# A change to a kernel

A Trainium2 kernel in raw Bass. Each change is traced through the code before it is run; then its result is given, and at the end why.

## The inputs

From the reference program:

~~~python
kernel_name = 'mk_sandwich_d2_jaxref_r8_ec12b3'
~~~

The reference program's inputs, by name, type and shape:

~~~text
L0_attn_x: float32 [4, 512, 256]
L0_attn_rms_w: float32 [256]
L0_attn_wq: float32 [256, 256]
L0_attn_bq: float32 [256]
L0_attn_wk: float32 [256, 256]
L0_attn_bk: float32 [256]
L0_attn_wv: float32 [256, 256]
L0_attn_bv: float32 [256]
L0_attn_wo: float32 [256, 256]
L0_attn_bo: float32 [256]
L0_ffn_Wg: float32 [256, 8]
L0_ffn_w1: float32 [8, 256, 1024]
L0_ffn_w2: float32 [8, 1024, 256]
L1_attn_W_qkv: float32 [768, 256]
L1_attn_W_proj: float32 [256, 256]
L1_ffn_gate_w: float32 [8, 256]
L1_ffn_w_gate: float32 [8, 128, 256]
L1_ffn_w_up: float32 [8, 128, 256]
L1_ffn_w_down: float32 [8, 256, 128]
L1_ffn_sh_gate: float32 [256, 256]
L1_ffn_sh_up: float32 [256, 256]
L1_ffn_sh_down: float32 [256, 256]
L1_ffn_se_gate_w: float32 [1, 256]
~~~

## The kernel

This version passes the check below. Parts that the changes do not touch are left out, as marked.

~~~python
from contextlib import ExitStack
import numpy as np
import concourse.bass as bass
from concourse import mybir
F32 = mybir.dt.float32
BF16 = mybir.dt.bfloat16
F32R = mybir.dt.float32r
I32 = mybir.dt.int32
U32 = mybir.dt.uint32
ALU = mybir.AluOpType
ACT = mybir.ActivationFunctionType
AX_X = mybir.AxisListType.X
P = 128
BATCH, SEQ, D = 4, 512, 256
HEADS, HD = 16, 16
KC = D // P
# ... lines 17 to 31 left out
E1, H1 = 8, 128
HB = E1 + 2
def held(eng, gate, on, value):
    eng.wait_ge(on, value)
    eng.sem_inc(gate, 1)
class Joining:
    def __init__(self, nc, ctx, keep, tag, then_stats=True, shift=None):
        self.nc, self.keep, self.then_stats, self.shift = nc, keep, then_stats, shift
        sb = lambda n, shape: ctx.enter_context(nc.sbuf_tensor(f"{tag}_{n}", shape, F32))
        sem = lambda n: ctx.enter_context(nc.semaphore(f"{tag}_{n}"))
# ... lines 42 to 86 left out
    def add(self, dve, k, n0):
# ... lines 88 to 92 left out
        dve.sem_inc(self.joined, 1)
# ... lines 94 to 195 left out
    last = BATCH - 1
# ... lines 197 to 226 left out
def attention_phase(nc, keep, w, layer, route, w1=None, w2=None, early=None, stacks=None, wide=None):
    wide = wide or []
# ... lines 229 to 238 left out
    ident, identb, mask_q, minus_half = keep["ident"], keep["identb"], keep["mask_q"], keep["minus_half"]
    ORDER = project_order(rope)
    SHARED = TILE_HEADS // HPG
    FILL, FIRST, FINAL, FILLS_AT, DONE_AT = misc_plan(rope, Q_TILES)
    held_sems = []
    with ExitStack() as ctx:
        def sb(name, shape, dt=F32):
            return ctx.enter_context(nc.sbuf_tensor(f"a{layer}_{name}", shape, dt))
        def psum(name, shape, dt=F32):
            return ctx.enter_context(nc.psum_tensor(f"a{layer}_{name}", shape, dt))
        def sem(name):
            held_sems.append(nc.alloc_semaphore(name=f"a{layer}_{name}"))
            return held_sems[-1]
# ... lines 252 to 254 left out
        identr = sb("identr", [P, P], F32R)
# ... lines 256 to 297 left out
        if rope:
# ... lines 299 to 307 left out
            before, ones = sb("before", [P, P], BF16), sb("ones", [P, P], BF16)
# ... lines 309 to 312 left out
            route_consts, ry_ready, chain = sem("route_consts"), sem("ry_ready"), sem("chain")
# ... lines 314 to 342 left out
        def _(sp):
# ... lines 344 to 388 left out
            for T in range(STEPS):
                b, g = divmod(T, GROUPS)
                if wide and g == 0:
                    if b > 0:
                        sp.wait_ge(wide_lo, b * len(wide))
# ... lines 394 to 413 left out
        def _(pool):
            def normalise(b, i):
# ... lines 416 to 422 left out
                nc.gpsimd.tensor_scalar(tile(sub, n), tile(x, n), mean[:, n:n + 1],
                                        (rin if rope else rstd)[:, n:n + 1], ALU.subtract, ALU.mult).then_inc(y_ready, 1)
# ... lines 425 to 434 left out
            def lower(b, which):
                pool.wait_ge(hi_done, b * 2 + which + 1)
                nc.gpsimd.tensor_tensor(lo[which][:, :], part[which][:, 0, :], hi[which][:, :].bitcast(F32),
                                        ALU.subtract).then_inc(pieces, 1)
# ... lines 439 to 443 left out
            def join(b, i):
# ... lines 445 to 447 left out
                nc.gpsimd.tensor_scalar(tile(sub, n), tile(sub, n), moments[:, 0, i, 0:1], inv[:, i:i + 1],
                                        ALU.subtract, ALU.mult).then_inc(normed, 1)
                pool.wait_ge(normed, n + 1)
                nc.gpsimd.tensor_tensor(tile(x, n), tile(x, n), tile(sub, n), ALU.add).then_inc(joined, 1)
            def first_root(which):
                pool.wait_ge(n_var_ready, which + 1)
                nc.gpsimd.tensor_tensor((rstd, rin)[which][:, TPB:TILES], n_var[:, TPB:TILES],
                                        minus_half[:, :].to_broadcast([P, TILES - TPB]), ALU.pow).then_inc(n_root, 1)
# ... lines 456 to 466 left out
            def first_lower(n):
                pool.wait_ge(first_hi, n + 1)
                cols = (slice(None), n // 2, slice(n % 2 * SEQ, (n % 2 + 1) * SEQ))
                nc.gpsimd.tensor_tensor(w1["lo"][cols], w1["raw"][cols], w1["hi"][cols].bitcast(F32),
                                        ALU.subtract).then_inc(first_lo, 1)
# ... lines 472 to 512 left out
            for T in range(STEPS + 2):
                b, g = divmod(T, GROUPS)
                for s in range(MAXES):
# ... lines 516 to 551 left out
                    if wide and g == 2 and s in (4, 6) and b < BATCH:
                        n = s // 2 - 2
                        pool.wait_ge(wide_hi, b * len(wide) + n + 1)
                        nc.gpsimd.tensor_tensor(wide_cols(wide[n][2], b), wide_raw[n][:, :, :],
                                                wide_cols(wide[n][1], b).bitcast(F32), ALU.subtract).then_inc(wide_lo, 1)
# ... lines 557 to 566 left out
        def _(act):
            def y_evac(b, c):
# ... lines 569 to 572 left out
                else:
                    nc.scalar.copy(y_t[:, c, :], bank(name)[:, :]).then_inc(free(name), 1)
            def buffer_free(b, j):
                need(act, pieces_out[j % 2], 32 * (b * PT // 2 + j // 2))
            def upper(b, which):
                act.wait_ge(turned, b * 2 + which + 1)
                buffer_free(b, which)
                nc.scalar.copy(hi[which][:, :], part[which][:, 0, :]).then_inc(hi_done, 1)
            def upper_evac(b, j):
# ... lines 582 to 584 left out
                nc.scalar.copy(hi[at % 2][:, :], bank(name)[:, :]).then_inc(hi_done, 1)
# ... lines 586 to 592 left out
            def less_evac(t, n):
                name = ("nm", t, n)
                filled(act, name)
                nc.scalar.copy(q_less[:, n, :], bank(name)[:, :]).then_inc(free(name), 1)
            def o_evac(b, c):
# ... lines 598 to 602 left out
                else:
                    nc.scalar.copy(o_t[:, c, :], bank(name)[:, :]).then_inc(free(name), 1)
# ... lines 605 to 610 left out
            def route_evac(b, c):
# ... lines 612 to 615 left out
                nc.scalar.copy(ry_t[:, c, :], bank(name)[:, :]).then_inc(free(name), 1)
# ... lines 617 to 622 left out
            def evac(name):
                kind, b, n = name
# ... lines 625 to 642 left out
            def clear_stack(i):
                nc.scalar.copy(k_st[i][:, :, :], level(0, k_st[i][:, :, :])).then_inc(cleared_rows, 1)
                nc.scalar.copy(q_st[i][:, :, :], level(0, q_st[i][:, :, :])).then_inc(q_zeroed, 1)
                act.wait_ge(cleared_rows, i + 1)
                for h in range(HPG):
                    base = h % PER_TILE * SLOT
                    rows = k_st[i][base:base + SLOT, h, :]
                    nc.scalar.copy(rows, keep["level"][base:base + SLOT, 1:2].to_broadcast([SLOT, SEQ])).then_inc(ones_in, 1)
            if not rope:
                clear_stack(0)
                nc.scalar.copy(nm[:, :, :, :], level(0, nm[:, :, :, :])).then_inc(v_zeroed, 1)
                for b in range(2):
                    for i in range(TPB):
                        nc.scalar.copy(v[:, b, i, :, HD:VW], level(0, v[:, b, i, :, HD:VW])).then_inc(v_zeroed, 1)
# ... lines 657 to 678 left out
            else:
                act.wait_ge(keep["early_in"]["bias_v"], 16)
                act.wait_ge(keep["early_in"]["bias_o"], 16)
                for rows in (slice(0, VW), slice(VW, 2 * VW)):
                    nc.scalar.copy(bias_rows[rows, :], bias_o[rows, :]).then_inc(bias_put, 1)
            for T in range(STEPS + 2):
                b, g = divmod(T, GROUPS)
                for s in range(MAXES):
# ... lines 687 to 699 left out
                    if s == 6 and 0 <= T - 2 < STEPS:
# ... lines 701 to 703 left out
                        nc.scalar.copy(pv_sb[:, :], ps_pv[:, :]).then_inc(pv_copied, 1)
                    if rope and (T, s) in ((13, 6), (14, 6)):
                        route_exp(T - 13)
                    if rope and (T, s) in ((10, 5), (10, 8), (11, 5), (11, 9)):
# ... lines 708 to 710 left out
                        nc.scalar.copy(w1["hi"][cols], w1["raw"][cols]).then_inc(first_hi, 1)
# ... lines 712 to 716 left out
                    if wide and g == 1 and s in (3, 6) and b < BATCH:
                        n = s // 3 - 1
                        act.wait_ge(wide_in, 32 * (b + 1))
                        nc.scalar.copy(wide_cols(wide[n][1], b), wide_raw[n][:, :, :]).then_inc(wide_hi, 1)
# ... lines 721 to 731 left out
        def _(pe):
            def mask(ps, at):
                return nc.tensor.matmul(ps[:, at:at + P], identb[:, :], mask_q[:, :], start=False, stop=True,
                                        skip_group_check=True)
            def max_unit(t, k):
# ... lines 737 to 739 left out
                for h, i, at in max_work(k):
                    wd = (i + 1) * P
                    last = nc.tensor.matmul(ps[:, at:at + wd], q_st[t % STACKS][:, h // PER_TILE, i * P:wd],
                                            k_st[t % STACKS][:, h, 0:wd], start=True, stop=(k < 10),
                                            skip_group_check=True)
# ... lines 745 to 747 left out
            def prob_unit(t, k):
# ... lines 749 to 753 left out
                for h, j, at in prob_work(k):
                    wd = SEQ - j * P
                    last = nc.tensor.matmul(ps[:, at:at + wd], k_st[t % STACKS][:, h, j * P:(j + 1) * P],
                                            q_less[:, h // PER_TILE, j * P:SEQ], start=True, stop=True,
                                            skip_group_check=True)
                last.then_inc(b_full, 1)
            def less(t, n):
# ... lines 761 to 765 left out
                for i in range(TPB):
                    nc.tensor.matmul(ps[:, i * P:(i + 1) * P], nm[:, n, i, :], identr[:, :], start=(i == 0), stop=False,
                                     skip_group_check=True)
                nc.tensor.matmul(ps[:, :], identr[:, :], q_st[t % STACKS][:, n, :], start=False, stop=True,
                                 skip_group_check=True).then_inc(m_full[FILL[name][0]], 1)
# ... lines 771 to 786 left out
            def fill(name, half):
                kind, b, n = name
# ... lines 789 to 915 left out
        def _(dve):
            def first_rows():
                for i in range(TPB):
                    nc.vector.tensor_scalar(tile(sub, i), tile(x, i), mean[:, i:i + 1], (rin if rope else rstd)[:, i:i + 1],
                                            ALU.subtract, ALU.mult).then_inc(y_first, 1)
            def small_constants():
                nc.vector.tensor_copy(identr[:, :], ident[:, :]).then_inc(identr_ready, 1)
# ... lines 923 to 925 left out
            def rotate(b, j):
# ... lines 927 to 933 left out
                dve.sem_inc(rotated, 1)
# ... lines 935 to 938 left out
            def lower_first():
                dve.wait_ge(hi_done, 2)
                dve.wait_ge(pieces, 1)
                nc.vector.tensor_tensor(lo[1][:, :], part[1][:, 0, :], hi[1][:, :].bitcast(F32),
                                        ALU.subtract).then_inc(pieces, 1)
            def lower_evac(b, j):
                name, at = ("pr", b, j), ORDER.index(j)
                dve.wait_ge(hi_done, b * PT + at + 1)
                nc.vector.tensor_tensor(lo[at % 2][:, :], bank(name)[:, :], hi[at % 2][:, :].bitcast(F32),
                                        ALU.subtract).then_inc(free(name), 1)
                dve.wait_ge(free(name), FILL[name][1] + 1)
                dve.sem_inc(pieces, 1)
# ... lines 951 to 990 left out
            def o_norm(t):
# ... lines 992 to 997 left out
                nc.vector.tensor_tensor(
                    sub[:, b * TPB:(b + 1) * TPB, g * HPG * HD:(g + 1) * HPG * HD].rearrange("p i (h d) -> p i h d", d=HD),
                    ps[:, :, :, 0:HD],
                    rsum[:, :, :].unsqueeze(3).to_broadcast([P, TPB, HPG, HD]), ALU.mult).then_inc(free(name), 1)
# ... lines 1002 to 1042 left out
            def after(ins):
                links[0] += 1
                ins.then_inc(chain, 1)
                dve.wait_ge(chain, links[0])
# ... lines 1047 to 1056 left out
            def choose_at(b):
                at = slice(b * TPB, (b + 1) * TPB)
                peak = top[:, at, 0:1]
                nc.vector.tensor_tensor(ex_in[:, at, 0:E0], logits[:, at, :], peak.to_broadcast([P, TPB, E0]),
                                        ALU.subtract).then_inc(to_exp, 1)
                nc.vector.tensor_tensor(ex_in[:, at, E0:E0 + 2], top[:, at, 0:2], peak.to_broadcast([P, TPB, 2]),
                                        ALU.subtract).then_inc(to_exp, 1)
# ... lines 1064 to 1067 left out
            def count(b):
# ... lines 1069 to 1078 left out
                dve.sem_inc(hot_ready, 1)
# ... lines 1080 to 1162 left out
            def evac(name):
                kind, b, n = name
# ... lines 1165 to 1221 left out
            for T in range(STEPS + 2):
                b, g = divmod(T, GROUPS)
                for s in range(MAXES):
# ... lines 1225 to 1238 left out
                    if rope and (T, s) == (1, 9):
                        dve.wait_ge(bias_put, 2)
                        nc.vector.tensor_tensor(bias_rows[VW:2 * VW, :], bias_o[VW:2 * VW, :],
                                                bias_rows[VW:2 * VW, :].bitcast(F32), ALU.subtract).then_inc(bias_split, 1)
# ... lines 1243 to 1311 left out
def setup_phase(nc, keep, x_in, early, stacks, w):
    x, ident, identb = keep["x"], keep["ident"], keep["identb"]
    with ExitStack() as ctx:
# ... lines 1315 to 1332 left out
        def _(act):
# ... lines 1334 to 1336 left out
            for i in (0, 2):
                act.wait_ge(rows_zeroed[i], 1)
                for h in range(HPG):
                    rows = slice(h * 32, h * 32 + 32)
                    nc.scalar.copy(k_st[i][rows, h, :], keep["level"][rows, 1:2].to_broadcast([32, SEQ])).then_inc(ones_put, 1)
# ... lines 1342 to 1369 left out
def norm_phase(nc, keep):
    x, mean, rstd, rin = keep["x"], keep["mean"], keep["rstd"], keep["rin"]
    lo, hi = 0, TPB
    with ExitStack() as ctx:
        def sb(n, shape, dt=F32):
            return ctx.enter_context(nc.sbuf_tensor(f"norm_{n}", shape, dt))
        def sem(n):
            return ctx.enter_context(nc.semaphore(f"norm_{n}"))
# ... lines 1378 to 1381 left out
        chain, var_ready, root_ready = sem("chain"), sem("var_ready"), sem("root_ready")
# ... lines 1383 to 1390 left out
        def _(dve):
            done = [0]
            def after(ins):
                done[0] += 1
                ins.then_inc(chain, 1)
                dve.wait_ge(chain, done[0])
# ... lines 1397 to 1411 left out
            after(nc.vector.tensor_tensor(rin[:, lo:hi], rin[:, lo:hi], rstd[:, lo:hi], ALU.mult))
def keep_all(nc, ctx):
    def sb(name, shape, dt=F32):
        return ctx.enter_context(nc.sbuf_tensor(f"kept_{name}", shape, dt))
    return {"x": sb("x", [P, XT, D]), "sub": sb("sub", [P, XT, D]), "mean": sb("mean", [P, XT]),
            "rstd": sb("rstd", [P, XT]), "rin": sb("rin", [P, XT]), "ident": sb("ident", [P, P]),
            "identb": sb("identb", [P, P], BF16), "mask_q": sb("mask_q", [P, P], BF16),
            "shift": sb("shift", [P, 2, TILES]), "minus_half": sb("minus_half", [P, 1]), "first": sb("first", [P, 1]), "level": sb("level", [P, 2]),
            "gate": ctx.enter_context(nc.semaphore("gate"))}
# ... lines 1421 to 1431 left out
def expert_phase(nc, keep, w, w1, w2):
    ident = keep["ident"]
    PAIR = 2
    HALF = CAP // 2
    U_FILLS, T_FILLS, O_FILLS = 2 * FC, -(-KC * CT // 4), -(-CT // 2)
    U_BANKS, T_BANKS, O_BANKS = 4, 2, 2
    W2_AT = 5
    with ExitStack() as ctx:
        def sb(n, shape, dt=F32):
            return ctx.enter_context(nc.sbuf_tensor(f"exp_{n}", shape, dt))
        def sem(n):
            return ctx.enter_context(nc.semaphore(f"exp_{n}"))
        def banks(n, count):
            return [ctx.enter_context(nc.psum_tensor(f"exp_ps_{n}{i}", [P, SEQ], F32)) for i in range(count)]
# ... lines 1446 to 1449 left out
        ps_u, ps_t, ps_o = banks("u", U_BANKS), banks("t", T_BANKS), banks("o", O_BANKS)
        rows_in, stored = [[sem(f"{n}{i}") for i in range(PAIR)] for n in ("rows_in", "stored")]
        w1_in, w2_in = sem("w1_in"), sem("w2_in")
        u_full, u_hi, u_free = sem("u_full"), sem("u_hi"), sem("u_free")
        t_full, t_hi, t_free = sem("t_full"), sem("t_hi"), sem("t_free")
# ... lines 1455 to 1464 left out
        def load_rows(sp, e, p):
            sp.dma_start(rows[p][:, :, :], dispatched[bass.ds(e * CAP, CAP), :].rearrange(
                "(p t) d -> p t d", t=CT)).then_inc(rows_in[p], 16)
# ... lines 1468 to 1476 left out
        def _(sp):
            for p in range(PAIR):
                sp.sem_inc(stored[p], 16)
            sp.sem_inc(w2_in, 16)
            sp.wait_ge(keep["first_rows"], 16)
            sp.sem_inc(rows_in[0], 16)
            load_rows(sp, 1, 1)
            load_weights(sp, "w1", w1, w1_in, 1)
            sp.wait_ge(t_full, T_FILLS)
            load_rows(sp, 2, 0)
            with sp.Fori(0, E0 // PAIR - 1) as it:
                for p in range(PAIR):
# ... lines 1489 to 1491 left out
                    held(sp, gate, t_full, fills(it, p, T_FILLS, 2 * T_FILLS))
# ... lines 1493 to 1499 left out
            sp.sem_inc(w1_in, 16)
# ... lines 1501 to 1509 left out
        def _(pool):
            pool.sem_inc(w1_ready, 1)
            def lower(of, hi_ready, count, ready):
                held(pool, gate, hi_ready, count)
                nc.gpsimd.tensor_tensor(of["lo"][:, :, :], of["raw"][:, :, :], of["hi"][:, :, :].bitcast(F32),
                                        ALU.subtract).then_inc(ready, 1)
# ... lines 1516 to 1520 left out
        def _(act):
            def t_upper(it, p, n):
                src, dst = t_block(n)
                act.wait_ge(t_full, fills(it, p, T_FILLS, n + 1))
                nc.scalar.copy(x_t[0][:, dst], ps_t[(p * T_FILLS + n) % T_BANKS][:, src]).then_inc(t_hi, 1)
            def upper(of, loaded, count, ready):
                act.wait_ge(loaded, count)
                nc.scalar.copy(of["hi"][:, :, :], of["raw"][:, :, :]).then_inc(ready, 1)
            for n in range(T_FILLS):
                t_upper(0, 0, n)
            with act.Fori(0, E0 // PAIR) as it:
                for p in range(PAIR):
                    for n in range(U_FILLS):
                        f, half = divmod(n, 2)
# ... lines 1535 to 1544 left out
        def _(dve):
            dve.sem_inc(u_free, U_BANKS)
            dve.sem_inc(t_free, T_BANKS)
            dve.sem_inc(o_free, O_BANKS)
            def t_lower(it, p, n):
                src, dst = t_block(n)
                dve.wait_ge(t_hi, fills(it, p, T_FILLS, n + 1))
                nc.vector.tensor_tensor(x_t[1][:, dst], ps_t[(p * T_FILLS + n) % T_BANKS][:, src],
                                        x_t[0][:, dst].bitcast(F32), ALU.subtract).then_inc(t_free, 1)
# ... lines 1554 to 1562 left out
            with dve.Fori(0, E0 // PAIR) as it:
                for p in range(PAIR):
                    for n in range(U_FILLS):
                        f, half = divmod(n, 2)
                        cols = slice(half * HALF, (half + 1) * HALF)
                        dve.wait_ge(u_hi, fills(it, p, U_FILLS, n + 1))
                        nc.vector.scalar_tensor_tensor(h[1][:, f, cols], ps_u[n % U_BANKS][:, 0:HALF], 0.0,
                                                       h[0][:, f, cols].bitcast(F32), ALU.max,
                                                       ALU.subtract).then_inc(u_free, 1)
# ... lines 1572 to 1578 left out
        def _(pe):
            def transposes(it, p, fill):
                pe.wait_ge(t_free, fills(it, p, T_FILLS, fill + 1))
                bank = ps_t[(p * T_FILLS + fill) % T_BANKS]
                for n in range(4 * fill, min(4 * fill + 4, KC * CT)):
                    c, t = divmod(n, CT)
                    last = nc.tensor.transpose(bank[:, n % 4 * P:(n % 4 + 1) * P],
                                               rows[p % PAIR][:, t, c * P:(c + 1) * P], ident[:, :])
                last.then_inc(t_full, 1)
# ... lines 1588 to 1617 left out
            with pe.Fori(0, E0 // PAIR) as it:
                for p in range(PAIR):
                    pe.wait_ge(t_free, fills(it, p, T_FILLS, T_FILLS + T_BANKS))
# ... lines 1621 to 1623 left out
                    for t in range(CT):
                        outputs(it, p, t)
                        if t == 0:
                            pe.wait_ge(rows_in[1 - p], it * 16 + 16 * (1 + p))
                        if t < T_FILLS:
                            transposes(it, p + 1, t)
def dense_phase(nc, keep, w, wide, out):
    x, sub, mean, rstd, ident = keep["x"], keep["sub"], keep["mean"], keep["rstd"], keep["ident"]
    NE = E1 + 1
    NR = NE + NE % 2
    LO_AT = 16
    BLOCKS = BATCH * HB
    H_BUFS = 4
    DOWN_LAG = 3
    with ExitStack() as ctx:
        def sb(n, shape, dt=F32):
            return ctx.enter_context(nc.sbuf_tensor(f"dense_{n}", shape, dt))
        def psum(n, shape, dt=F32):
            return ctx.enter_context(nc.psum_tensor(f"dense_{n}", shape, dt))
        def sem(n):
            return ctx.enter_context(nc.semaphore(f"dense_{n}"))
        def pair(n, shape):
            return [sb(f"{n}_{part}", shape, F32R) for part in ("hi", "lo")]
        (_, *w_gate), (_, *w_up) = wide
        w_r, w_r_raw = pair("w_r", [P, KC, NR]), sb("w_r_raw", [P, KC, NR])
        w_down, w_down_raw = pair("w_down", [P, HB, D]), sb("w_down_raw", [P, HB, D])
        y_t = pair("y_t", [P, 2, KC, SEQ])
        scores = sb("scores", [P, TPB, NE])
        top, top_at, top_atf = sb("top", [P, TPB, 8]), sb("top_at", [P, TPB, 8], U32), sb("top_atf", [P, TPB, 2])
        diff, two = sb("diff", [P, 2, TPB]), sb("two", [P, 2, TPB])
# ... lines 1654 to 1661 stand in the diff
        ps_d = [[psum(f"ps_d{i}{j}", [P, SEQ]) for j in range(2)] for i in range(2)]
        w_in, down_in, consts, r_ready = sem("w_in"), sem("down_in"), sem("consts"), sem("r_ready")
        parts_clear, selects = sem("parts_clear"), sem("selects")
        down_hi, down_lo = sem("down_hi"), sem("down_lo")
        y_ready, y_hi, t_full, t_free = sem("y_ready"), sem("y_hi"), sem("t_full"), sem("t_free")
        chain, diff_ready, two_ready, mix_ready = sem("chain"), sem("diff_ready"), sem("two_ready"), sem("mix_ready")
        g_full, silu_done, u_full, product_done = sem("g_full"), sem("silu_done"), sem("u_full"), sem("product_done")
        x_full, mixed_done, h_hi, h_lo = sem("x_full"), sem("mixed_done"), sem("h_hi"), sem("h_lo")
        down_done, out_done, stored, gate = sem("down_done"), sem("out_done"), sem("stored"), keep["gate"]
# ... lines 1671 to 1683 stand in the diff
            sp.wait_ge(stored, 16 * BATCH)
        @block.gpsimd
        def _(pool):
            nc.gpsimd.iota(numbers[:, :], [[1, E1]], base=0, channel_multiplier=0,
                           allow_small_or_imprecise_dtypes=True).then_inc(consts, 1)
            nc.gpsimd.memset(mix_parts[:, :, :].bitcast(F32), 0.0).then_inc(parts_clear, 1)
            nc.gpsimd.tensor_tensor(select[:, :, :], ident[:, 0:NE].unsqueeze(2).to_broadcast([P, NE, P]),
                                    ident[:, LO_AT:LO_AT + NE].unsqueeze(2).to_broadcast([P, NE, P]),
                                    ALU.add).then_inc(selects, 1)
            for m in range(BLOCKS + 1):
                b, n = divmod(m, HB)
                if m < HB:
                    pool.wait_ge(down_hi, n + 1)
                    nc.gpsimd.tensor_tensor(w_down[1][:, n, :], w_down_raw[:, n, :], w_down[0][:, n, :].bitcast(F32),
                                            ALU.subtract).then_inc(down_lo, 1)
                if m > 0:
                    pool.wait_ge(h_hi, m)
                    nc.gpsimd.tensor_tensor(h[1][:, (m - 1) % H_BUFS, :], mixed[(m - 1) % 2][:, :],
                                            h[0][:, (m - 1) % H_BUFS, :].bitcast(F32), ALU.subtract).then_inc(h_lo, 1)
                if n in (0, 1) and b + 1 < BATCH:
                    for i in range(2 * n, 2 * n + 2):
                        at = (b + 1) * TPB + i
                        nc.gpsimd.tensor_scalar(sub[:, at, :], x[:, at, :], mean[:, at:at + 1], rstd[:, at:at + 1],
                                                ALU.subtract, ALU.mult).then_inc(y_ready, 1)
# ... lines 1708 to 1715 left out
        def _(act):
            def y_upper(b, c):
                act.wait_ge(t_full, b * 4 + c + 1)
                if b > 1:
                    act.wait_ge(u_full, (b - 1) * HB)
                nc.scalar.copy(y_t[0][:, b % 2, c, :], ps_t[:, :]).then_inc(y_hi, 1)
            def sigmoids(b):
                act.wait_ge(diff_ready, b + 1)
                nc.scalar.activation(two[:, :, :], diff[:, :, :], ACT.Sigmoid).then_inc(two_ready, 1)
# ... lines 1725 to 1731 stand in the diff
                               ps_d[b % 2][j][:, :].rearrange("p (i d) -> p i d", i=2)).then_inc(out_done, 1)
            for c in range(KC):
                y_upper(0, c)
            for m in range(BLOCKS + 1):
                b, n = divmod(m, HB)
                if m < BLOCKS:
# ... lines 1738 to 1741 left out
                if m < HB:
                    act.wait_ge(down_in, 16)
                    nc.scalar.copy(w_down[0][:, n, :], w_down_raw[:, n, :]).then_inc(down_hi, 1)
# ... lines 1745 to 1748 left out
                if m > 0:
                    act.wait_ge(mixed_done, m)
                    if m > H_BUFS:
                        act.wait_ge(down_done, m - H_BUFS)
                    nc.scalar.copy(h[0][:, (m - 1) % H_BUFS, :], mixed[(m - 1) % 2][:, :]).then_inc(h_hi, 1)
# ... lines 1754 to 1764 left out
        def _(pe):
            def exact(out, lhs, rhs, first, final):
                for n, (i, j) in enumerate(PASSES):
                    last = nc.tensor.matmul(out, lhs(i), rhs(j), start=(first and n == 0),
                                            stop=(final and n == len(PASSES) - 1), skip_group_check=True)
                return last
            def transposes(b, c):
                if b > 0:
                    pe.wait_ge(y_ready, b * TPB)
                if b * 4 + c > 0:
                    pe.wait_ge(t_free, b * 4 + c)
                for i in range(TPB):
                    last = nc.tensor.transpose(ps_t[:, i * P:(i + 1) * P], sub[:, b * TPB + i, c * P:(c + 1) * P],
                                               ident[:, :])
                last.then_inc(t_full, 1)
            def score(b):
                pe.wait_ge(t_free, b * 4 + 2)
                if b == 0:
                    pe.wait_ge(r_ready, 2)
                for i in range(TPB):
                    for c in range(KC):
                        last = exact(ps_t[:, i * NR:(i + 1) * NR], lambda m: y_t[m][:, b % 2, c, i * P:(i + 1) * P],
                                     lambda m: w_r[m][:, c, :], c == 0, c == KC - 1)
                last.then_inc(t_full, 1)
            def mix_transposes(b):
# ... lines 1790 to 1797 stand in the diff
                if n == 0:
                    pe.wait_ge(t_free, b * 4 + 2)
                if m > 0:
                    pe.wait_ge(silu_done, m)
                for c in range(KC):
                    last = exact(ps_g[:, :], lambda k: w_gate[k][:, c, n * H1:(n + 1) * H1],
                                 lambda k: y_t[k][:, b % 2, c, :], c == 0, c == KC - 1)
                last.then_inc(g_full, 1)
                if m > 0:
                    pe.wait_ge(product_done, m)
                for c in range(KC):
                    last = exact(ps_u[:, :], lambda k: w_up[k][:, c, n * H1:(n + 1) * H1],
# ... lines 1810 to 1823 stand in the diff
                if b == 0:
                    pe.wait_ge(down_lo, n + 1)
                if n == 0 and b > 1:
                    pe.wait_ge(out_done, (b - 1) * 2)
                pe.wait_ge(h_lo, m + 1)
                for i in range(TPB):
                    last = exact(ps_d[b % 2][i // 2][:, i % 2 * D:(i % 2 + 1) * D],
                                 lambda k: h[k][:, m % H_BUFS, i * P:(i + 1) * P], lambda k: w_down[k][:, n, :],
                                 n == 0 and i % 2 == 0, n == HB - 1)
# ... lines 1833 to 1835 left out
            score(0)
            for m in range(BLOCKS + DOWN_LAG):
                b, n = divmod(m, HB)
                if m < BLOCKS:
# ... lines 1840 to 1846 stand in the diff
                if b + 1 < BATCH:
                    if n in (2, 3):
                        transposes(b + 1, n - 2)
                    if n == 5:
# ... lines 1851 to 1854 left out
        def _(dve):
# ... lines 1856 to 1861 left out
            nc.vector.tensor_tensor(w_r[1][:, :, :], w_r_raw[:, :, :], w_r[0][:, :, :].bitcast(F32),
                                    ALU.subtract).then_inc(r_ready, 1)
            def y_lower(b, c):
                dve.wait_ge(y_hi, b * 2 + c + 1)
                nc.vector.tensor_tensor(y_t[1][:, b % 2, c, :], ps_t[:, :], y_t[0][:, b % 2, c, :].bitcast(F32),
# ... lines 1867 to 1873 stand in the diff
                    .then_inc(t_free, 1)
                dve.wait_ge(t_free, b * 4 + 3)
                for i in range(TPB):
                    last = nc.vector.max(top[:, i, :], scores[:, i, 0:E1])
                after(last, b, 1)
                for i in range(TPB):
                    last = nc.vector.max_index(top_at[:, i, :], top[:, i, :], scores[:, i, 0:E1])
                nc.vector.tensor_tensor(diff[:, 0, :], top[:, :, 0], top[:, :, 1], ALU.subtract)
                after(nc.vector.tensor_tensor(diff[:, 1, :], top[:, :, 1], top[:, :, 0], ALU.subtract), b, 2)
                dve.sem_inc(diff_ready, 1)
                after(nc.vector.tensor_copy(top_atf[:, :, :], top_at[:, :, 0:2]), b, 3)
                if b == 0:
                    dve.wait_ge(consts, 1)
                for k in range(2):
                    last = nc.vector.tensor_tensor(hot[:, k, :, :], numbers[:, :].unsqueeze(1).to_broadcast([P, TPB, E1]),
                                                   top_atf[:, :, k:k + 1].to_broadcast([P, TPB, E1]), ALU.is_equal)
                after(last, b, 4)
            def weigh(b):
                dve.wait_ge(two_ready, b * 2 + 2)
                for k in range(2):
# ... lines 1894 to 1907 stand in the diff
            nc.vector.tensor_copy(identr[:, :], ident[:, :]).then_inc(r_ready, 1)
            dve.wait_ge(r_ready, 3)
            choose(0)
            for m in range(BLOCKS + 1):
                b, n = divmod(m, HB)
                if m < BLOCKS:
                    dve.wait_ge(silu_done, m + 1)
                    dve.wait_ge(u_full, m + 1)
                    if m > 1:
                        dve.wait_ge(mixed_done, m - 1)
                    nc.vector.tensor_tensor(product[m % 2][:, :], gated[m % 2][:, :], ps_u[:, :],
                                            ALU.mult).then_inc(product_done, 1)
# ... lines 1920 to 1930 stand in the diff
                        y_lower(b + 1, n - 2)
                    if n == 5:
                        choose(b + 1)
                    if n == 7:
# ... lines 1935 to 1960 left out
            join.all_on_vector(dve, BATCH - 1, (BATCH - 1) * TPB)
def program(nc, io, out):
    with ExitStack() as ctx:
        keep = keep_all(nc, ctx)
# ... lines 1965 to 1970 stand in the diff
        keep["first_rows"] = ctx.enter_context(nc.semaphore("first_rows"))
        keep["table_in"] = ctx.enter_context(nc.semaphore("table_in"))
        route = {"gates": ctx.enter_context(nc.sbuf_tensor("gates", [P, 2, TILES], F32)),
                 "get_at": ctx.enter_context(nc.sbuf_tensor("get_at", [P, 2, TILES], U32))}
        with ExitStack() as moe:
# ... lines 1976 to 1979 left out
            experts = {n[3:]: a for n, a in io.items() if n.startswith("m0_")} | {"dispatched": dispatched,
                                                                                 "results": results}
            first = {n[3:]: a for n, a in io.items() if n.startswith("a0_")} | experts | {"scratch": scratch[0]}
            with ExitStack() as soon:
                early = {n: soon.enter_context(nc.sbuf_tensor(f"early_{n}", shape, F32))
                         for n, shape in (EARLY | SECOND).items()}
                stacks = stack_buffers(lambda n, shape, dt=F32: soon.enter_context(nc.sbuf_tensor(f"a0_{n}", shape, dt)), True)
                setup_phase(nc, keep, io["x"], early, stacks, first)
                norm_phase(nc, keep)
                attention_phase(nc, keep, first, 0, route, w1, w2, early, stacks)
            w2 |= {part: moe.enter_context(nc.sbuf_tensor(f"w2_{part}", [P, FC, D], F32R)) for part in ("hi", "lo")}
            expert_phase(nc, keep, experts, w1, w2)
        wide = [(io[f"m1_{n}"], *(ctx.enter_context(nc.sbuf_tensor(f"w_{n}_{part}", [P, KC, HB * H1], F32R))
# ... lines 1993 to 1999 stand in the diff
    g = {n[len("L0_attn_"):]: v for n, v in a.items() if n.startswith("L0_attn_")}
    r = {"x": g["x"]}
    r["a0_qk"] = chunked(np.stack([head_columns(g[n], d, every) for n in ("wq", "wk") for d in (even, odd)], axis=1))
    r["a0_v"], r["a0_o"] = chunked(g["wv"]), chunked(g["wo"])
# ... lines 2004 to 2013 left out
    f = {n[len("L1_ffn_"):]: v for n, v in a.items() if n.startswith("L1_ffn_")}
    r["m1_r"] = chunked(np.concatenate([f["gate_w"], f["se_gate_w"], np.zeros_like(f["se_gate_w"])]).T)
    for n in ("gate", "up"):
        r[f"m1_{n}"] = chunked(np.concatenate([f[f"w_{n}"].reshape(E1 * H1, D), f[f"sh_{n}"]]).T)
    down = np.concatenate([f["w_down"].transpose(0, 2, 1).reshape(E1 * H1, D), f["sh_down"].T])
    r["m1_down"] = chunked(down)
    return {n: np.ascontiguousarray(v) for n, v in r.items()}
def kernel(**inputs):
# ... lines 2022 to 2024 left out
    arrays = {f"in_{n}": v for n, v in laid_out(inputs).items()}
    io = {n[3:]: nc.dram_tensor(n, v.shape, mybir.dt.from_np(v.dtype), kind="ExternalInput").ap()
          for n, v in arrays.items()}
    out = nc.dram_tensor("out", (BATCH, SEQ, D), F32, kind="ExternalOutput").ap()
    program(nc, io, out)
    return run_bass_kernel_spmd(nc, [arrays], core_ids=[0]).results[0]["out"]
~~~

## The check

Each version is built for the chip and then run in the instruction-level simulator with its race detector on. The run must end, and the outputs must be finite and agree with the reference within bounds. A version can fail by a data race, a semaphore race, a deadlock, NaN or inf, wrong values, a read of memory that it has not written, or a refusal by the build. The simulator fills memory that was never written with NaN and refuses most reads of bytes that still belong to an earlier tile.

## Change 1, to the kernel above

~~~diff
--- before.py
+++ after.py
@@ -1654,8 +1654,9 @@
         numbers = sb("numbers", [P, E1])
         hot, mix = sb("hot", [P, 2, TPB, E1]), sb("mix", [P, TPB, NE])
         mix_parts = sb("mix_parts", [P, TPB, P], F32R)
-        mix_t = sb("mix_t", [P, 2, SEQ], F32R)
+        mix_t = sb("mix_t", [P, SEQ], F32R)
         select, identr = sb("select", [P, NE, P], F32R), sb("identr", [P, P], F32R)
+        mix_f, mix_rows = sb("mix_f", [NE, SEQ]), [sb(f"mix_rows{i}", [P, NE, SEQ]) for i in range(2)]
         gated, product, mixed = [[sb(f"{n}{i}", [P, SEQ]) for i in range(2)] for n in ("gated", "product", "mixed")]
         h = pair("h", [P, H_BUFS, SEQ])
         ps_g, ps_u, ps_x, ps_t = [psum(f"ps_{n}", [P, SEQ]) for n in "guxt"]
@@ -1671,13 +1672,27 @@
         shift_sum, shift_ready = sb("shift_sum", [P, TILES]), sem("shift_ready")
         join = Joining(nc, ctx, keep, "dense_join", then_stats=False, shift=shift_sum)
         late, late_row = Joining(nc, ctx, keep, "late"), (BATCH - 1) * TPB
-        CHAIN_N = 8
+        rows_made, rows_stored = sem("rows_made"), sem("rows_stored")
+        rows_in = [[sem(f"rows_in{i}{k}") for k in range(NE // 3)] for i in range(2)]
+        CHAIN_0, CHAIN_N = 8, 6
         block = ctx.enter_context(nc.Block())
+        def spread_rows(sp, b):
+            sp.wait_ge(rows_made, b)
+            sp.dma_start(w["mix_rows"][b], mix_f[:, :]).then_inc(rows_stored, 16)
+            sp.wait_ge(rows_stored, 16 * b)
+            if b > 2:
+                sp.wait_ge(mixed_done, (b - 1) * HB)
+            for k in range(NE // 3):
+                sp.dma_start(mix_rows[b % 2][:, 3 * k:3 * k + 3, :],
+                             w["mix_rows"][b, 3 * k:3 * k + 3].unsqueeze(0).to_broadcast([P, 3, SEQ]))\
+                  .then_inc(rows_in[b % 2][k], 16)
         @block.sync
         def _(sp):
             sp.dma_start(w_r_raw[:, :, :], w["r"]).then_inc(w_in, 16)
             sp.dma_start(w_down_raw[:, :, :], w["down"]).then_inc(down_in, 16)
             for b in range(BATCH):
+                if b + 1 < BATCH:
+                    spread_rows(sp, b + 1)
                 sp.wait_ge(join.joined, b + 1)
                 sp.dma_start(out[b].rearrange("(n p) d -> p n d", p=P),
                              x[:, b * TPB:(b + 1) * TPB, :]).then_inc(stored, 16)
@@ -1725,7 +1740,14 @@
                 nc.scalar.activation(mix[:, :, E1], scores[:, :, E1], ACT.Sigmoid).then_inc(two_ready, 1)
             def mix_evac(b):
                 act.wait_ge(t_full, b * 4 + 4)
-                nc.scalar.copy(mix_t[:, b % 2, :], ps_t[:, :]).then_inc(t_free, 1)
+                if b == 0:
+                    nc.scalar.copy(mix_t[:, :], ps_t[:, :]).then_inc(t_free, 1)
+                else:
+                    if b > 1:
+                        act.wait_ge(rows_stored, 16 * (b - 1))
+                    nc.scalar.copy(mix_f[:, :], ps_t[0:NE, :]).then_inc(t_free, 1)
+                    act.wait_ge(t_free, b * 4 + 4)
+                    act.sem_inc(rows_made, 1)
             def out_evac(b, j):
                 act.wait_ge(down_done, (b + 1) * HB)
                 nc.scalar.copy(sub[:, b * TPB + 2 * j:b * TPB + 2 * j + 2, :],
@@ -1790,8 +1812,11 @@
                 pe.wait_ge(t_free, b * 4 + 3)
                 pe.wait_ge(mix_ready, b + 1)
                 for i in range(TPB):
-                    last = nc.tensor.matmul(ps_t[:, i * P:(i + 1) * P], mix_parts[:, i, :], identr[:, :], start=True,
-                                            stop=True, skip_group_check=True)
+                    if b == 0:
+                        last = nc.tensor.matmul(ps_t[:, i * P:(i + 1) * P], mix_parts[:, i, :], identr[:, :], start=True,
+                                                stop=True, skip_group_check=True)
+                    else:
+                        last = nc.tensor.transpose(ps_t[0:NE, i * P:(i + 1) * P], mix[:, i, :], ident[:, :])
                 last.then_inc(t_full, 1)
             def hidden(m):
                 b, n = divmod(m, HB)
@@ -1810,14 +1835,12 @@
                                  lambda k: y_t[k][:, b % 2, c, :], c == 0, c == KC - 1)
                 last.then_inc(u_full, 1)
             def spread(m):
-                b, n = divmod(m, HB)
-                if n == 0:
-                    pe.wait_ge(t_free, b * 4 + 4)
                 if m == 0:
+                    pe.wait_ge(t_free, 4)
                     pe.wait_ge(selects, 1)
                 else:
                     pe.wait_ge(mixed_done, m)
-                nc.tensor.matmul(ps_x[:, :], select[:, min(n, E1), :], mix_t[:, b % 2, :], start=True,
+                nc.tensor.matmul(ps_x[:, :], select[:, min(m, E1), :], mix_t[:, :], start=True,
                                  stop=True).then_inc(x_full, 1)
             def down(m):
                 b, n = divmod(m, HB)
@@ -1840,7 +1863,7 @@
                     hidden(m)
                 if m == 1:
                     mix_transposes(0)
-                if 0 < m <= BLOCKS:
+                if 0 < m <= HB:
                     spread(m - 1)
                 if m >= DOWN_LAG:
                     down(m - DOWN_LAG)
@@ -1867,7 +1890,7 @@
                                         ALU.subtract).then_inc(t_free, 1)
             def after(ins, b, c):
                 ins.then_inc(chain, 1)
-                dve.wait_ge(chain, b * CHAIN_N + c)
+                dve.wait_ge(chain, c if b == 0 else CHAIN_0 + (b - 1) * CHAIN_N + c)
             def choose(b):
                 dve.wait_ge(t_full, b * 4 + 3)
                 nc.vector.tensor_copy(scores[:, :, :], ps_t[:, 0:TPB * NR].rearrange("p (i e) -> p i e", e=NR)[:, :, 0:NE])\
@@ -1894,14 +1917,14 @@
                     last = nc.vector.tensor_tensor(hot[:, k, :, :], hot[:, k, :, :],
                                                    two[:, k, :].unsqueeze(2).to_broadcast([P, TPB, E1]), ALU.mult)
                 after(last, b, 5)
+                if b > 1:
+                    dve.wait_ge(t_full, (b - 1) * 4 + 4)
                 after(nc.vector.tensor_tensor(mix[:, :, 0:E1], hot[:, 0, :, :], hot[:, 1, :, :], ALU.add), b, 6)
                 if b == 0:
                     dve.wait_ge(parts_clear, 1)
-                else:
-                    dve.wait_ge(t_full, (b - 1) * 4 + 4)
-                after(nc.vector.tensor_copy(mix_parts[:, :, 0:NE], mix[:, :, :]), b, 7)
-                after(nc.vector.tensor_tensor(mix_parts[:, :, LO_AT:LO_AT + NE], mix[:, :, :],
-                                              mix_parts[:, :, 0:NE].bitcast(F32), ALU.subtract), b, 8)
+                    after(nc.vector.tensor_copy(mix_parts[:, :, 0:NE], mix[:, :, :]), b, 7)
+                    after(nc.vector.tensor_tensor(mix_parts[:, :, LO_AT:LO_AT + NE], mix[:, :, :],
+                                                  mix_parts[:, :, 0:NE].bitcast(F32), ALU.subtract), b, 8)
                 dve.sem_inc(mix_ready, 1)
             for c in range(KC):
                 y_lower(0, c)
@@ -1920,11 +1943,16 @@
                 if m == 0:
                     weigh(0)
                 if m > 0:
-                    dve.wait_ge(x_full, m)
+                    of, e = divmod(m - 1, HB)
+                    if of == 0:
+                        dve.wait_ge(x_full, m)
+                    elif e < NE and e % 3 == 0:
+                        dve.wait_ge(rows_in[of % 2][e // 3], 16 * ((of + 1) // 2))
                     dve.wait_ge(product_done, m)
                     if m > 2:
                         dve.wait_ge(h_lo, m - 2)
-                    nc.vector.tensor_tensor(mixed[(m - 1) % 2][:, :], product[(m - 1) % 2][:, :], ps_x[:, :],
+                    weights = ps_x[:, :] if of == 0 else mix_rows[of % 2][:, min(e, E1), :]
+                    nc.vector.tensor_tensor(mixed[(m - 1) % 2][:, :], product[(m - 1) % 2][:, :], weights,
                                             ALU.mult).then_inc(mixed_done, 1)
                 if b + 1 < BATCH:
                     if n in (2, 3):
@@ -1965,6 +1993,7 @@
         scratch = [nc.dram_tensor(f"scratch{i}", (2, n, 3, P, SEQ), F32, kind="Internal").ap() for i, n in enumerate((2, 4))]
         dispatched = nc.dram_tensor("dispatched", ((E0 + 1) * CAP, D), F32, kind="Internal").ap()
         results = nc.dram_tensor("results", (SLOTS, D), F32, kind="Internal").ap()
+        mix_rows = nc.dram_tensor("mix_rows", (BATCH, E1 + 1, SEQ), F32, kind="Internal").ap()
         keep["cleared"] = ctx.enter_context(nc.semaphore("cleared"))
         keep["x_loaded"] = [ctx.enter_context(nc.semaphore(f"x_loaded{b}")) for b in range(BATCH)]
         keep["early_in"] = {n: ctx.enter_context(nc.semaphore(f"early_{n}")) for n in EARLY | SECOND}
@@ -1993,7 +2022,7 @@
                                   for part in ("hi", "lo"))) for n in ("gate", "up")]
         attention_phase(nc, keep, {n[3:]: a for n, a in io.items() if n.startswith("a1_")}
                         | {"scratch": scratch[1], "results": results}, 1, route, wide=wide)
-        dense_phase(nc, keep, {n[3:]: a for n, a in io.items() if n.startswith("m1_")}, wide, out)
+        dense_phase(nc, keep, {n[3:]: a for n, a in io.items() if n.startswith("m1_")} | {"mix_rows": mix_rows}, wide, out)
 def laid_out(inputs):
     a = {n: np.asarray(v) for n, v in inputs.items()}
     even, odd, every = list(range(0, HD, 2)), list(range(1, HD, 2)), list(range(HEADS))
~~~

### Trace

1. Hunks in order.
- Buffers: `mix_t` shrinks to `[P, SEQ]`; new `mix_f` `[NE, SEQ]` and two `mix_rows{i}` `[P, NE, SEQ]`.
- Semaphores `rows_made`, `rows_stored`, six `rows_in`; `CHAIN_0, CHAIN_N = 8, 6`; `spread_rows` on the sync queue, called before each `join.joined` wait.
- `mix_evac`: b == 0 fills `mix_t`, otherwise `mix_f`, then `rows_made`.
- `mix_transposes`: b > 0 transposes `mix` into `ps_t[0:NE]`.
- `spread`: only m = 0..9, one `t_free` wait.
- `after`: new count formula. `weigh`: the `t_full` wait moves before the `mix` write, and `mix_parts` is written only for b == 0.
- The mixing product reads `ps_x` or `mix_rows`.
- DRAM tensor `mix_rows` `(BATCH, 9, SEQ)`, passed in through `w`.

2. Space. Does 36 KiB more fit? Each `mix_rows{i}` is 9*512*4 = 18432 bytes, so 36864 for two; `mix_f` adds 2048 and `mix_t` returns 2048. Visible parts per partition: `x` and `sub` 32768 if XT is 16, the wide weights 40960, `w_down` with raw 30720, `y_t` 16384, `mix_parts` 2048, `mix_t` 2048, `select` 4608, `identr` 512, `mix_f` 2048, `mix_rows` 36864, gated/product/mixed 12288, `h` 16384. That is 197632 bytes, plus small tiles, against about 212992 usable. XT and the `Joining` buffers are left out, so the total cannot be formed; about 15 KB remains for them. PSUM keeps 4 + 4 banks. This stays a residual risk.

3. Chain counts. For b = 0, c runs 1..8. For b = 1, `choose` issues 4 increments (9..12), and `weigh` 5 and 6 (13, 14). The formula gives 8 + 0 + c = 9..14. For b = 3: 8 + 12 + c = 21..26, after 20 earlier increments. Every count matches, and all are made on one engine in order.

4. Transpose legality. `nc.tensor.transpose(ps_t[0:NE, i * P:(i + 1) * P], mix[:, i, :], ident[:, :])`: input [128, 9] fp32, identity [128, 128] fp32, output [9, 128] in one bank. Four of them fill columns 0..511, and the scalar copy reads `ps_t[0:NE, :]`, exactly what was written. The start partition is 0. Each is a whole result, so clearing written-bits between them harms nothing: no later accumulation adds to them.

5. Who writes `mix` before the PE reads it? Column E1 comes from the sigmoid on the scalar engine, and `weigh` waits `two_ready` b*2+2. Columns 0..7 come from the add, completed by `after(..., b, 6)`. Then `mix_ready` rises, and the PE waits `mix_ready` b+1. Both parts are covered.

6. Is `mix` overwritten while the PE reads it? Vector side: for b = 2, `dve.wait_ge(t_full, (b - 1) * 4 + 4)` = 8 is the completion of `mix_transposes(1)`. For b = 1 there is no PE reader, since batch 0 went through `mix_parts`; its DVE readers end at chain 8 before `diff_ready` reaches 2. Scalar side: the sigmoid of batch 2 writes column E1 waiting only on `diff_ready` 3. The same engine has earlier run `mix_evac(1)`, which waits `t_full` 8, if the scalar stream takes batches in order. The call lines are left out, but `mix_evac(1)` frees `ps_t`: `transposes(2, 0)` waits `t_free` 8, the score of batch 2 follows it, and `choose(2)` raises `diff_ready` only after `t_full` 11. Thus `t_free` 8, hence `t_full` 8, precedes the sigmoid on every schedule.

7. `mix_parts` loses its `t_full` guard. After the GpSimd memset that `parts_clear` signals, it is written only in `weigh(0)`, and the PE reads it only in `mix_transposes(0)`. No later writer exists.

8. `ps_t` rotation. Per batch there are four fills and four frees. `mix_evac(b)` still gives the fourth, and the next transposes wait `t_free` (b+1)*4. The removed wait in `spread` for later batches guarded only `mix_t`. Inside `mix_evac`, the wait `t_free` b*4+4 can be met only when its own copy finished: the next free needs `transposes(b+1, 0)`, which waits that same value. So `rows_made` means that `mix_f` is written.

9. `mix_f` reuse. `mix_evac(2)` waits `rows_stored` 16 and `mix_evac(3)` waits 32, the full completions of the earlier stores. The Trainium skill's DMA page says only the full increment means landed and that a shared queue does not order a DMA that reads behind an earlier DMA that writes; the broadcast loads follow `sp.wait_ge(rows_stored, 16 * b)` with only one such store in flight. The DRAM read after write is ordered.

10. `rows_in` numbers. b=1 uses pair 1, wait 16*((1+1)//2) = 16. b=2 uses pair 0, wait 16*(3//2) = 16. b=3 uses pair 1, wait 32. Chunks are rows 0-2, 3-5, 6-8, and waits stand at e = 0, 3, 6; e = 9 reads row min(9, 8) = 8, covered at e = 6. No two loads share a semaphore in flight: b=3 loads follow `mixed_done` 20, past every batch 1 wait.

11. Buffer overwrite. For b=3, `mixed_done` ≥ 20 is completion of products m-1 = 0..19, all readers of `mix_rows[1]` in batch 1. For b=2, slot 0 has no earlier reader, because batch 0 used `ps_x`.

12. `spread` trips. `0 < m <= HB` gives spread(0)..spread(9), `x_full` 1..10. The vector engine waits `x_full` m for of = 0, m = 1..10. `select` index min(9, 8) = 8 is in range. spread(0) waits `t_free` 4, the `mix_t` copy. Later ones wait `mixed_done` m before overwriting `ps_x`. Without spread, PE pace is held by `product_done` and `h_lo`, which guard `ps_u` and `h` themselves; `y_upper` waits `u_full` for `y_t`. Nothing visible leaned on the dropped waits.

13. Deadlock through the sync queue? spread_rows(1) needs `mix_evac(1)`, which the old `spread(10)` also needed before DVE m = 11. Then the queue waits `joined` 1 before spread_rows(2), needed by DVE at m = 21. Batch 0's output evacuation follows `down_done` 10, issued at PE m = 12, so joining it can happen in batch 1; it needs no batch 2 rows. The join calls are left out, so their exact n is not seen. Only a join of batch 0 placed after m = 21 on DVE would close a cycle; `mix_evac(3)` waiting `rows_stored` 32 at about m = 28 depends on the same link.

14. Source and operand forms. `[b, 3k:3k+3]` is [3, 512], unsqueezed and broadcast to [128, 3, 512]; a source may repeat, and the destination matches. The product takes two SBUF inputs starting at partition 0, of equal shape [128, 512]. The DRAM name `mix_rows` differs from the prefixed SBUF names, and `w["mix_rows"]` is in the merged dictionary.

15. Weighing. No count, lifetime or shape disagrees in the printed lines. What remains is the unformed space total and the unseen position of the joins. The riskiest new access is the batch 3 load into `mix_rows[1]`, closed by `sp.wait_ge(mixed_done, (b - 1) * HB)`. The forecast is that the version passes.

Verdict before the run: it passes the check (chance of passing: 84 in 100).

### Result

The version passed the check. It also gave the right result on a Trainium2 chip.

## Why change 1 passed

A near version failed with a semaphore race:

~~~text
SemaphoreRace: DVE (I-11955) waits for semaphore $185 dense_rows_in1 >= 16, which can be met by SP (I-9970) (incremented it to 16) and also by SP (I-9978) (incremented it to 144): on hardware the wait may pass after either.
~~~

From that version to this one:

~~~diff
--- before.py
+++ after.py
@@ -1674,5 +1674,5 @@
         late, late_row = Joining(nc, ctx, keep, "late"), (BATCH - 1) * TPB
         rows_made, rows_stored = sem("rows_made"), sem("rows_stored")
-        rows_in = [sem(f"rows_in{i}") for i in range(2)]
+        rows_in = [[sem(f"rows_in{i}{k}") for k in range(NE // 3)] for i in range(2)]
         CHAIN_0, CHAIN_N = 8, 6
         block = ctx.enter_context(nc.Block())
@@ -1683,7 +1683,8 @@
             if b > 2:
                 sp.wait_ge(mixed_done, (b - 1) * HB)
-            for e in range(NE):
-                sp.dma_start(mix_rows[b % 2][:, e, :], w["mix_rows"][b, e].unsqueeze(0).to_broadcast([P, SEQ]))\
-                  .then_inc(rows_in[b % 2], 16)
+            for k in range(NE // 3):
+                sp.dma_start(mix_rows[b % 2][:, 3 * k:3 * k + 3, :],
+                             w["mix_rows"][b, 3 * k:3 * k + 3].unsqueeze(0).to_broadcast([P, 3, SEQ]))\
+                  .then_inc(rows_in[b % 2][k], 16)
         @block.sync
         def _(sp):
@@ -1946,6 +1947,6 @@
                     if of == 0:
                         dve.wait_ge(x_full, m)
-                    elif e < NE:
-                        dve.wait_ge(rows_in[of % 2], 16 * ((of - 1) // 2 * NE + e + 1))
+                    elif e < NE and e % 3 == 0:
+                        dve.wait_ge(rows_in[of % 2][e // 3], 16 * ((of + 1) // 2))
                     dve.wait_ge(product_done, m)
                     if m > 2:
~~~

The likeliest break was the completion count of the broadcast loads. In the near version nine loads of one batch were issued back to back on the single semaphore `rows_in[b % 2]`, and the vector engine waited for 16, 32 and so on up to 144, one step per row.

The message shows this: the wait on `dense_rows_in1 >= 16` can be met by I-9970 (to 16) and also by I-9978 (to 144), nine increments of 16. The deciding rule is on the skill's DMA page and in the message: DMAs complete in no fixed order, and two in flight on one semaphore can fill each other's count. The wait could then pass before row 0 had landed.

Now each chunk of three rows has its own `rows_in[b % 2][k]`, waited at e = 0, 3, 6. Each semaphore has one load in flight. Only pair 1 is used twice, for b = 1 and b = 3 (16, then 32). The second load comes after `sp.wait_ge(mixed_done, (b - 1) * HB)`, that is 20, so all batch 1 waits and reads are over. That line also protects the bytes of `mix_rows[1]`. This version passed the simulator and gave the right result on the chip.

The trace in hindsight. Step 10 decided it: "No two loads share a semaphore in flight", with 16, 16, 32 recounted correctly.
Step 13 is false in "Only a join of batch 0 placed after m = 21 on DVE would close a cycle": `spread_rows(sp, 3)` stands behind the wait for `joined` 2, and its rows are needed at m = 31, so a batch 1 join after that would also close one.
Step 1 is false in "called before each `join.joined` wait": `if b + 1 < BATCH` leaves out the last of four.
Steps 2 and 13 rested on left-out lines; the run settles both, since the version built and ended. Step 6 first leaned on unseen calls, then closed by `t_free` 8.

To carry over. When several DMAs are issued without a wait between them, check that each awaited part has its own semaphore, or that the wait asks for the total of all in flight; for a reused semaphore, find the wait that keeps the next load behind the previous batch's waits, or behind the increments those waits count.
